# Whole shifted-window transformer block (norm, window attention, MLP, residual) as a five-engine raw program with hand-placed semaphores

A Trainium2 kernel in raw Bass, reviewed for correctness before it was run.

## The reference

~~~python
import numpy as np
import jax
import jax.numpy as jnp
def _softmax(x, axis=-1):
    return jax.nn.softmax(x, axis=axis)
def _gelu(x):
    return jax.nn.gelu(x, approximate=True)
def _silu(x):
    return jax.nn.silu(x)
def _sigmoid(x):
    return jax.nn.sigmoid(x)
def _layernorm(x, axis=-1, eps=1e-5):
    m = jnp.mean(x, axis=axis, keepdims=True)
    v = jnp.var(x, axis=axis, keepdims=True)
    return (x - m) / jnp.sqrt(v + eps)
def _scatter_add(tgt, idx, src, axis=0):
    return tgt.at[idx].add(src)
def _segment_sum(src, seg, n):
    return jax.ops.segment_sum(src, seg, n)
kernel_name = 'mk_conv_seq_d1_conv_nchw192_cba063'
def setup_inputs(seed: int = 0):
    np.random.seed(seed)
    _w = jnp.asarray
    def _rec_inputs():
        import jax
        import jax.numpy as jnp
        _gk = jax.random.key(seed)
        x = 7.572e-06 + 1 * jax.random.normal(jax.random.fold_in(_gk, 1), (16, 192, 56, 56), jnp.float32)
        return x
    x = _rec_inputs()
    def _L0_conv_setup():
        import jax, jax.numpy as jnp
        import numpy as np
        DIM = 192
        WIN = 7
        HEADS = 6
        SHIFT = 3
        HID = 4 * DIM
        def _ln(x, w, b, eps=1e-05):
            m = jnp.mean(x, axis=-1, keepdims=True)
            v = jnp.var(x, axis=-1, keepdims=True)
            return (x - m) * jax.lax.rsqrt(v + eps) * w + b
        key = jax.random.key(seed)
        ks = jax.random.split(key, 8)
        B, C, H, W = (16, DIM, 56, 56)
        s = lambda k, shape, fan: jax.random.normal(k, shape, jnp.float32) * (1.0 / np.sqrt(fan))
        return {'x': jax.random.normal(ks[0], (B, C, H, W), jnp.float32), 'norm1_w': jnp.ones((C,), jnp.float32), 'norm1_b': jnp.zeros((C,), jnp.float32), 'qkv_w': s(ks[1], (3 * C, C), C), 'qkv_b': jnp.zeros((3 * C,), jnp.float32), 'proj_w': s(ks[2], (C, C), C), 'proj_b': jnp.zeros((C,), jnp.float32), 'norm2_w': jnp.ones((C,), jnp.float32), 'norm2_b': jnp.zeros((C,), jnp.float32), 'fc1_w': s(ks[3], (HID, C), C), 'fc1_b': jnp.zeros((HID,), jnp.float32), 'fc2_w': s(ks[4], (C, HID), HID), 'fc2_b': jnp.zeros((C,), jnp.float32)}
    _L0_conv_all = _L0_conv_setup()
    _L0_conv_in = {k: v for k, v in _L0_conv_all.items() if k in ('norm1_w', 'norm1_b', 'qkv_w', 'qkv_b', 'proj_w', 'proj_b', 'norm2_w', 'norm2_b', 'fc1_w', 'fc1_b', 'fc2_w', 'fc2_b', )}
    del _L0_conv_all
    return {
        "x": x,
        "L0_conv_norm1_w": _L0_conv_in["norm1_w"],
        "L0_conv_norm1_b": _L0_conv_in["norm1_b"],
        "L0_conv_qkv_w": _L0_conv_in["qkv_w"],
        "L0_conv_qkv_b": _L0_conv_in["qkv_b"],
        "L0_conv_proj_w": _L0_conv_in["proj_w"],
        "L0_conv_proj_b": _L0_conv_in["proj_b"],
        "L0_conv_norm2_w": _L0_conv_in["norm2_w"],
        "L0_conv_norm2_b": _L0_conv_in["norm2_b"],
        "L0_conv_fc1_w": _L0_conv_in["fc1_w"],
        "L0_conv_fc1_b": _L0_conv_in["fc1_b"],
        "L0_conv_fc2_w": _L0_conv_in["fc2_w"],
        "L0_conv_fc2_b": _L0_conv_in["fc2_b"],
    }
def reference(x, L0_conv_norm1_w, L0_conv_norm1_b, L0_conv_qkv_w, L0_conv_qkv_b, L0_conv_proj_w, L0_conv_proj_b, L0_conv_norm2_w, L0_conv_norm2_b, L0_conv_fc1_w, L0_conv_fc1_b, L0_conv_fc2_w, L0_conv_fc2_b):
    import jax
    import jax.numpy as jnp
    def _L0_conv_ref(x, norm1_w, norm1_b, qkv_w, qkv_b, proj_w, proj_b, norm2_w, norm2_b, fc1_w, fc1_b, fc2_w, fc2_b):
        import jax, jax.numpy as jnp
        import numpy as np
        DIM = 192
        WIN = 7
        HEADS = 6
        SHIFT = 3
        HID = 4 * DIM
        def _ln(x, w, b, eps=1e-05):
            m = jnp.mean(x, axis=-1, keepdims=True)
            v = jnp.var(x, axis=-1, keepdims=True)
            return (x - m) * jax.lax.rsqrt(v + eps) * w + b
        B, C, H, W = x.shape
        shift = SHIFT if H > WIN and W > WIN else 0
        shortcut = x
        xl = jnp.transpose(x, (0, 2, 3, 1))
        xl = _ln(xl, norm1_w, norm1_b)
        if shift > 0:
            xl = jnp.roll(xl, shift=(-shift, -shift), axis=(1, 2))
        nH, nW = (H // WIN, W // WIN)
        xw = xl.reshape(B, nH, WIN, nW, WIN, C)
        xw = jnp.transpose(xw, (0, 1, 3, 2, 4, 5)).reshape(-1, WIN * WIN, C)
        Bw, N, _ = xw.shape
        dh = C // HEADS
        qkv = jnp.einsum('bnc,oc->bno', xw, qkv_w) + qkv_b
        qkv = qkv.reshape(Bw, N, 3, HEADS, dh)
        q, k, v = (qkv[:, :, 0], qkv[:, :, 1], qkv[:, :, 2])
        scale = dh ** (-0.5)
        attn = jnp.einsum('bnhd,bmhd->bhnm', q, k) * scale
        attn = jax.nn.softmax(attn, axis=-1)
        out = jnp.einsum('bhnm,bmhd->bnhd', attn, v).reshape(Bw, N, C)
        out = jnp.einsum('bnc,oc->bno', out, proj_w) + proj_b
        xl = out.reshape(B, nH, nW, WIN, WIN, C)
        xl = jnp.transpose(xl, (0, 1, 3, 2, 4, 5)).reshape(B, H, W, C)
        if shift > 0:
            xl = jnp.roll(xl, shift=(shift, shift), axis=(1, 2))
        xl = _ln(xl, norm2_w, norm2_b)
        h = jnp.einsum('bhwc,oc->bhwo', xl, fc1_w) + fc1_b
        h = jax.nn.gelu(h, approximate=False)
        h = jnp.einsum('bhwo,co->bhwc', h, fc2_w) + fc2_b
        return jnp.transpose(h, (0, 3, 1, 2)) + shortcut
    def _gn(v, G=32, eps=1e-5):
        B_, C_, H_, W_ = v.shape
        g = v.reshape(B_, G, C_ // G, H_, W_)
        m = jnp.mean(g, axis=(2, 3, 4), keepdims=True)
        s = jnp.var(g, axis=(2, 3, 4), keepdims=True)
        return ((g - m) / jnp.sqrt(s + eps)).reshape(v.shape)
    def _ln_c(v, eps=1e-6):
        m = jnp.mean(v, axis=1, keepdims=True)
        s = jnp.var(v, axis=1, keepdims=True)
        return (v - m) / jnp.sqrt(s + eps)
    def _ln_t(v, eps=1e-5):
        m = jnp.mean(v, axis=-1, keepdims=True)
        s = jnp.var(v, axis=-1, keepdims=True)
        return (v - m) / jnp.sqrt(s + eps)
    def _to_tokens(v):
        B_, C_, H_, W_ = v.shape
        return v.reshape(B_, C_, H_ * W_).transpose(0, 2, 1)
    def _from_tokens(t, like):
        B_, C_, H_, W_ = like.shape
        return t.transpose(0, 2, 1).reshape(B_, C_, H_, W_)
    x = _L0_conv_ref(x, L0_conv_norm1_w, L0_conv_norm1_b, L0_conv_qkv_w, L0_conv_qkv_b, L0_conv_proj_w, L0_conv_proj_b, L0_conv_norm2_w, L0_conv_norm2_b, L0_conv_fc1_w, L0_conv_fc1_b, L0_conv_fc2_w, L0_conv_fc2_b)
    return x
_drawn_inputs = setup_inputs
def setup_inputs(seed=0):
    import zlib
    import numpy as np
    out = dict(_drawn_inputs(seed))
    spreads = {'L0_conv_norm1_w': (1.0, 0.2),
     'L0_conv_norm1_b': (0.0, 0.1),
     'L0_conv_qkv_b': (0.0, 0.1),
     'L0_conv_proj_b': (0.0, 0.1),
     'L0_conv_norm2_w': (1.0, 0.2),
     'L0_conv_norm2_b': (0.0, 0.1),
     'L0_conv_fc1_b': (0.0, 0.1),
     'L0_conv_fc2_b': (0.0, 0.1)}
    factors = {}
    for name, (base, spread) in spreads.items():
        noise = np.random.default_rng([zlib.crc32(name.encode()), seed]).standard_normal(out[name].shape)
        drawn = base * np.exp(spread * noise) if base else spread * noise
        out[name] = jnp.asarray(drawn.astype(out[name].dtype))
    for name, factor in factors.items():
        out[name] = (out[name] * factor).astype(out[name].dtype)
    return out
~~~

## The kernel

A first version; none has passed the check yet.

The kernel runs the Swin block over 128 units, each one row of eight 7×7 windows, with x, attention and MLP kept on chip per unit. The MLP of unit s-1 is interleaved with the attention of unit s so that TensorE stays busy. Norm weights are folded into the qkv and fc1 weights, and the large products use float32r hi/lo splits to keep nearly fp32 accuracy. Four PSUM banks are recycled through 27 uses per unit by the counting semaphores `s_bank`, while `hid` and `yps` serve the MLP.

~~~python
import numpy as np
import concourse.bass as bass
from concourse import mybir
from contextlib import ExitStack
F32 = mybir.dt.float32
F32R = mybir.dt.float32r
ALU = mybir.AluOpType
ACT = mybir.ActivationFunctionType
AX = mybir.AxisListType
B, C, H, W = 16, 192, 56, 56
WIN, SHIFT, HEADS = 7, 3, 6
DH = C // HEADS
HID = 4 * C
N = WIN * WIN
NW = W // WIN
T = NW * N
UPB = H // WIN
UNITS = B * UPB
CM = 128
CR = C - CM
MT = HID // 128
PAIRS = NW // 2
TP = 2 * N
WP = 64
SP = WP + N
ROWS = [2, 2, 2, 1]
CHUNKS = [[W * r for r in ROWS], [TP] * PAIRS]
TM = max(CHUNKS[0])
SLOTS = 4
SCALE = float(DH) ** -0.5
EPS = 1e-5
PA = 4 * W - SHIFT
PB = T - SHIFT
SMALL = 16 * (12 + 6 + 4 + MT)
LOADS = 6
BANK_USES = [("ln1", 0, 0), ("ln1", 1, 1), ("xn1", 0, 2), ("xn1", 1, 3),
             ("qkv", 0, 0), ("qkv", 1, 1), ("qkv", 2, 2), ("qkv", 3, 3), ("qkv", 4, 0),
             ("vt", 0, 1), ("vt", 1, 2),
             ("s", 0, 0), ("s", 1, 1), ("s", 2, 2), ("s", 3, 3),
             ("pt", 0, 3), ("pt", 1, 0), ("o", 0, 1), ("o", 1, 2), ("pt", 2, 3), ("pt", 3, 0),
             ("proj", 0, 3), ("proj", 1, 0), ("ln2", 0, 1), ("ln2", 1, 2), ("xn2", 0, 0), ("xn2", 1, 3)]
BANK_OF = {(n, i): b for n, i, b in BANK_USES}
USES = [sum(1 for u in BANK_USES if u[2] == b) for b in range(4)]
USE_NO = {(n, i): sum(1 for u in BANK_USES[:k] if u[2] == b) for k, (n, i, b) in enumerate(BANK_USES)}
PARTS = [((4, 6), (0, 4)), ((0, 4), (0, 2)), ((0, 4), (2, 4))]
QKV_COLS = [(2 * C, CM), (2 * C + CM, CR), (0, CM), (C, CM), (CM, CR), (C + CM, CR)]
QKV_TILES = [(0, 128), (128, 64), (192, 128), (320, 128), (448, 128)]
def nth(unit, per_unit, i):
    return unit * per_unit + (i + 1)
def swin_block_program(nc, x, n1w, n1b, qkv_wt, qkv_b, proj_wt, proj_b, n2w, n2b,
                       fc1_wt, fc1_b, fc2_wt, fc2_b, out):
    ctx = ExitStack()
    with ctx:
        def sb(name, shape, dt=F32):
            return ctx.enter_context(nc.sbuf_tensor(name, shape, dt))
        def sem(name):
            return ctx.enter_context(nc.semaphore(name))
        ident = sb("ident", [128, 128])
        half = sb("half", [128, 2 * PAIRS])
        NQ, NF = 3 * C, HID
        wq = [sb(f"wq_{p}", [128, NQ], F32R) for p in ("mh", "ml", "rh", "rl")]
        wp = [sb(f"wp_{p}", [128, C], F32R) for p in ("mh", "ml", "rh", "rl")]
        w1 = [sb(f"w1_{p}", [128, NF], F32R) for p in ("mh", "ml", "rh", "rl")]
        w2h = sb("w2h", [128, MT, C], F32R)
        w2l = sb("w2l", [128, MT, CM], F32R)
        w2r = sb("w2r", [128, MT, 128], F32R)
        bq = sb("bq", [128, 5])
        bp = sb("bp", [128, 2])
        b1 = sb("b1", [128, MT])
        b2 = sb("b2", [128, 2])
        raw_m = sb("raw_m", [128, NF])
        raw_r = sb("raw_r", [128, NF])
        raw_2 = sb("raw_2", [128, MT, C])
        scl_m = sb("scl_m", [128, NF])
        scl_r = sb("scl_r", [128, NF])
        nwb = sb("nwb", [128, 8])
        xt = sb("xt", [128, SLOTS, 2, T])
        st = [sb(f"st{i}", [TM, PAIRS, 6]) for i in range(2)]
        mv = [sb(f"mv{i}", [TM, PAIRS, 2]) for i in range(2)]
        ve = [sb(f"ve{i}", [TM, PAIRS]) for i in range(2)]
        rs = [sb(f"rs{i}", [TM, PAIRS]) for i in range(2)]
        xn = sb("xn", [TM, PAIRS, C])
        x1 = [sb(f"x1_{p}", [128, T], F32R) for p in ("h", "l", "r")]
        x2 = [sb(f"x2_{p}", [128, T], F32R) for p in ("h", "l", "r")]
        qm = sb("qm", [128, T])
        km = sb("km", [128, T])
        qr = sb("qr", [CR, T])
        kr = sb("kr", [CR, T])
        vm = sb("vm", [128, NW, WP])
        vr = sb("vr", [CR, NW, WP])
        vbd = sb("vbd", [128, NW, 3, WP])
        pr = sb("pr", [SP, PAIRS, HEADS * WP])
        mx = sb("mx", [SP, HEADS, PAIRS])
        sm = sb("sm", [SP, HEADS, PAIRS])
        rc = sb("rc", [SP, HEADS, PAIRS])
        pt = sb("pt", [SP, 2, 3, 128])
        o = [sb(f"o_{p}", [128, T], F32R) for p in ("h", "l", "r")]
        pj = sb("pj", [128, 2, T])
        hf = sb("hf", [128, 2, T])
        hh = sb("hh", [128, 2, T], F32R)
        hl = sb("hl", [128, 2, T], F32R)
        yl = sb("yl", [CR, T])
        xr = sb("xr", [CR, T])
        att = ctx.enter_context(nc.psum_tensor("att", [128, 4, 512], F32))
        hid = [ctx.enter_context(nc.psum_tensor(f"hid{i}", [128, 512], F32)) for i in range(2)]
        yps = [ctx.enter_context(nc.psum_tensor(f"yps{i}", [128, 512], F32)) for i in range(2)]
        def bank(name, i):
            return att[:, BANK_OF[name, i], :]
        s_raw = [sem(f"raw_loaded_{i}") for i in range(4)]
        s_small = sem("small_loaded")
        s_id = sem("ident_made")
        s_zero = sem("pads_zeroed")
        s_scaled = sem("weights_scaled")
        s_split = sem("weights_split")
        s_rawfree = sem("raw_used_by_bias_products")
        s_bias_mm = sem("bias_products_done")
        s_bias = sem("biases_ready")
        s_x = [sem(f"x_loaded_{i}") for i in range(SLOTS)]
        s_st = [sem(f"out_stored_{i}") for i in range(SLOTS)]
        s_bank = [sem(f"att_bank_free_{i}") for i in range(4)]
        s_pe = {n: sem(f"pe_{n}") for n in ("ln1", "xn1", "qkv", "vt", "s", "pt", "o", "proj", "ln2", "xn2", "fc1", "fc2")}
        s_stats = [sem(f"bn_stats_done_{i}") for i in range(2)]
        s_mv = [sem(f"mean_var_done_{i}") for i in range(2)]
        s_ve = [sem(f"var_eps_done_{i}") for i in range(2)]
        s_rs = [sem(f"rstd_done_{i}") for i in range(2)]
        s_norm = [sem(f"normalised_{i}") for i in range(2)]
        s_hi = {n: sem(f"hi_{n}") for n in ("x1", "x2", "o")}
        s_lo = {n: sem(f"lo_{n}") for n in ("x1", "x2", "o")}
        s_qkv = sem("qkv_in_sbuf")
        s_vbd = sem("vbd_ready")
        s_mx = sem("row_max")
        s_sub = sem("max_subtracted")
        s_exp = sem("exp_done")
        s_sum = sem("row_sum")
        s_rec = sem("sum_reciprocal")
        s_prob = sem("probabilities")
        s_ptc = sem("pt_in_sbuf")
        s_pj = sem("proj_in_sbuf")
        s_gelu = sem("gelu_done")
        s_hh = sem("hidden_hi")
        s_hl = sem("hidden_lo")
        s_ylo = sem("y_rem_lo_copied")
        s_xr = sem("y_rem_residual")
        s_fin = sem("output_ready")
        xf = x.rearrange("b c h w -> b c (h w)")
        of = out.rearrange("b c h w -> b c (h w)")
        def runs(i):
            a = i * T + SHIFT * W + SHIFT
            b = (a + PA) % (H * W)
            return [(a, PA, 0), (b, PB - PA, PA), (a - SHIFT, SHIFT, PB)]
        def rows_by_window(ap, j):
            r0, n = sum(ROWS[:j]), ROWS[j]
            return ap.rearrange("p (w r c) -> p r w c", r=WIN, w=NW)[:, r0:r0 + n]
        def windows_by_row(ap, j):
            return ap.rearrange("p (r w c) -> p w r c", r=WIN, w=NW)[:, 2 * j:2 * j + 2]
        def probs(i):
            (h0, h1), (j0, j1) = PARTS[i]
            return pr.rearrange("p j (h m) -> p h j m", h=HEADS)[:, h0:h1, j0:j1, 0:N]
        def rows(t, i):
            (h0, h1), (j0, j1) = PARTS[i]
            return t[:, h0:h1, j0:j1]
        def five(ps, w, c0, m, act, n=T):
            wmh, wml, wrh, wrl = w
            xh, xl, xrr = act
            nc.tensor.matmul(ps, wmh[:, c0:c0 + m], xh[:, :], start=True, stop=False)
            nc.tensor.matmul(ps, wml[:, c0:c0 + m], xh[:, :], start=False, stop=False)
            nc.tensor.matmul(ps, wmh[:, c0:c0 + m], xl[:, :], start=False, stop=False)
            nc.tensor.matmul(ps, wrh[:, c0:c0 + m], xrr[:, :], start=False, stop=False)
            return nc.tensor.matmul(ps, wrl[:, c0:c0 + m], xrr[:, :], start=False, stop=True)
        block = ctx.enter_context(nc.Block())
        @block.sync
        def _(sp):
            def load(b, i):
                u = b * UPB + i
                slot = i % SLOTS
                if not (isinstance(u, int) and u < SLOTS):
                    sp.wait_ge(s_st[slot], (b * 2 + i // SLOTS) * (16 * LOADS))
                for px, n, at in runs(i):
                    sp.dma_start(xt[:, slot, 0, at:at + n], xf[b, 0:CM, px:px + n]).then_inc(s_x[slot], 16)
                    sp.dma_start(xt[0:CR, slot, 1, at:at + n], xf[b, CM:C, px:px + n]).then_inc(s_x[slot], 16)
            def store(b, i):
                slot = i % SLOTS
                sp.wait_ge(s_fin, b * (2 * UPB) + (2 * i + 2))
                for px, n, at in runs(i):
                    sp.dma_start(of[b, 0:CM, px:px + n], xt[:, slot, 0, at:at + n]).then_inc(s_st[slot], 16)
                    sp.dma_start(of[b, CM:C, px:px + n], xt[0:CR, slot, 1, at:at + n]).then_inc(s_st[slot], 16)
            for k, (vec, cols) in enumerate(((n1w, 0), (n1b, 2), (n2w, 4), (n2b, 6))):
                sp.dma_start(nwb[:, cols:cols + 1], vec[0:CM].rearrange("(p a) -> p a", a=1)).then_inc(s_small, 16)
                for h in range(2):
                    sp.dma_start(nwb[h * CR:(h + 1) * CR, cols + 1:cols + 2],
                                 vec[CM:C].rearrange("(p a) -> p a", a=1)).then_inc(s_small, 16)
            at = 0
            for c0, m in QKV_COLS:
                t, r = next((k, at - s) for k, (s, n) in enumerate(QKV_TILES) if s <= at < s + n)
                sp.dma_start(bq[r:r + m, t:t + 1], qkv_b[c0:c0 + m].rearrange("(p a) -> p a", a=1)).then_inc(s_small, 16)
                at += m
            for vec, dst in ((proj_b, bp), (fc2_b, b2)):
                sp.dma_start(dst[:, 0:1], vec[0:CM].rearrange("(p a) -> p a", a=1)).then_inc(s_small, 16)
                sp.dma_start(dst[0:CR, 1:2], vec[CM:C].rearrange("(p a) -> p a", a=1)).then_inc(s_small, 16)
            for m in range(MT):
                sp.dma_start(b1[:, m:m + 1], fc1_b[m * 128:(m + 1) * 128].rearrange("(p a) -> p a", a=1)).then_inc(s_small, 16)
            at = 0
            for c0, m in QKV_COLS:
                sp.dma_start(raw_m[:, at:at + m], qkv_wt[0:CM, c0:c0 + m]).then_inc(s_raw[0], 16)
                for h in range(2):
                    sp.dma_start(raw_r[h * CR:(h + 1) * CR, at:at + m], qkv_wt[CM:C, c0:c0 + m]).then_inc(s_raw[0], 16)
                at += m
            load(0, 0)
            load(0, 1)
            sp.dma_start(raw_2[:, :, :], fc2_wt.rearrange("(m p) n -> p m n", p=128)).then_inc(s_raw[3], 16)
            for n, (wt, cols) in enumerate(((proj_wt, C), (fc1_wt, NF))):
                sp.wait_ge(s_rawfree, n + 1)
                sp.dma_start(raw_m[:, 0:cols], wt[0:CM, :]).then_inc(s_raw[n + 1], 16)
                for h in range(2):
                    sp.dma_start(raw_r[h * CR:(h + 1) * CR, 0:cols], wt[CM:C, :]).then_inc(s_raw[n + 1], 16)
            def step(b, i):
                if i < UPB - 1:
                    load(b, i + 1)
                elif not (isinstance(b, int) and b == B - 1):
                    load(b + 1, 0)
                if i > 0:
                    store(b, i - 1)
                elif not (isinstance(b, int) and b == 0):
                    store(b - 1, UPB - 1)
            for i in range(1, UPB):
                step(0, i)
            with sp.Fori(1, B - 1) as b:
                for i in range(UPB):
                    step(b, i)
            for i in range(UPB):
                step(B - 1, i)
            store(B - 1, UPB - 1)
            for slot in range(SLOTS):
                sp.wait_ge(s_st[slot], 16 * LOADS * (UNITS // SLOTS))
        def steps(eng, attention_and_mlp, last_mlp):
            for k in range(SLOTS):
                attention_and_mlp(k, k, 0)
            with eng.Fori(1, UNITS // SLOTS) as it:
                for k in range(SLOTS):
                    attention_and_mlp(it * SLOTS + k, k, it)
            last_mlp(UNITS - 1, SLOTS - 1)
        @block.tensor
        def _(pe):
            pe.wait_ge(s_id, 2)
            pe.wait_ge(s_small, SMALL)
            def claim(name, i, s):
                b = BANK_OF[name, i]
                n = USE_NO[name, i]
                if not isinstance(s, int) or s * USES[b] + n > 0:
                    pe.wait_ge(s_bank[b], s * USES[b] + n)
            pe.wait_ge(s_raw[0], 16 * 18)
            for t, (c0, m) in enumerate(QKV_TILES):
                nc.tensor.matmul(hid[0][0:m, t:t + 1], raw_m[:, c0:c0 + m], nwb[:, 2:3], start=True, stop=False)
                last = nc.tensor.matmul(hid[0][0:m, t:t + 1], raw_r[0:CR, c0:c0 + m], nwb[0:CR, 3:4], start=False, stop=True)
            last.then_inc(s_bias_mm, 1)
            pe.wait_ge(s_raw[2], 16 * 3)
            for m in range(MT):
                nc.tensor.matmul(hid[1][:, m:m + 1], raw_m[:, m * 128:(m + 1) * 128], nwb[:, 6:7], start=True, stop=False)
                last = nc.tensor.matmul(hid[1][:, m:m + 1], raw_r[0:CR, m * 128:(m + 1) * 128], nwb[0:CR, 7:8], start=False, stop=True)
            last.then_inc(s_bias_mm, 1)
            pe.wait_ge(s_zero, 1)
            pe.wait_ge(s_split, 4)
            pe.wait_ge(s_bias, 2)
            def to_tokens(name, ln, s, tile_m, tile_r):
                for j, n in enumerate(CHUNKS[ln]):
                    c, cc = j // 2, j % 2
                    if cc == 0:
                        claim(name, c, s)
                    at = sum(CHUNKS[ln][:j])
                    ps = bank(name, c)[0:n, cc * C:(cc + 1) * C]
                    nc.tensor.transpose(ps[:, 0:CM], tile_m[:, at:at + n], ident[:, :])
                    last = nc.tensor.transpose(ps[:, CM:C], tile_r[:, at:at + n], ident[0:CR, 0:CR])
                    if cc == 1:
                        last.then_inc(s_pe[name], 1)
            def to_channels(name, ln, s, place):
                claim(name, 0, s)
                claim(name, 1, s)
                for g, (c0, m) in enumerate(((0, CM), (CM, CR))):
                    for j, n in enumerate(CHUNKS[ln]):
                        if g == 0:
                            pe.wait_ge(s_norm[ln], nth(s, PAIRS, j))
                        last = nc.tensor.transpose(place(bank(name, g)[0:m, 0:T], j), xn[0:n, j, c0:c0 + m], ident[0:n, 0:n])
                    last.then_inc(s_pe[name], 1)
            def fc1(v, m):
                if m == 0:
                    pe.wait_ge(s_lo["x2"], nth(v, 2, 1))
                if not isinstance(v, int) or MT * v + m >= 2:
                    pe.wait_ge(s_gelu, v * MT + (m - 1))
                five(hid[m % 2][:, 0:T], w1, m * 128, 128, x2).then_inc(s_pe["fc1"], 1)
            def fc2(v, m):
                pe.wait_ge(s_hl, nth(v, MT, m))
                if m == 0 and not (isinstance(v, int) and v == 0):
                    pe.wait_ge(s_fin, v * 2)
                a, z = m == 0, m == MT - 1
                b = m % 2
                ym, yr = yps[0][:, 0:T], yps[1][:, 0:T]
                nc.tensor.matmul(ym, w2h[:, m, 0:CM], hh[:, b, :], start=a, stop=False)
                nc.tensor.matmul(ym, w2l[:, m, :], hh[:, b, :], start=False, stop=False)
                nc.tensor.matmul(yr, w2r[:, m, :], hh[:, b, :], start=a, stop=z, skip_group_check=True)
                nc.tensor.matmul(ym, w2h[:, m, 0:CM], hl[:, b, :], start=False, stop=z)
                nc.tensor.matmul(yr[0:CR], w2h[:, m, CM:C], hl[:, b, :], start=False, stop=z,
                                 skip_group_check=True).then_inc(s_pe["fc2"], 1)
            def scores(s):
                for g in range(4):
                    claim("s", g, s)
                for w in range(NW):
                    j, wi = w // 2, w % 2
                    for h in range(HEADS):
                        q, k, g, at = (qm, km, h, N * j) if h < 4 else (qr, kr, h - 4, N * (PAIRS + j))
                        last = nc.tensor.matmul(att[WP * wi:WP * wi + N, g, at:at + N],
                                                q[DH * g:DH * g + DH, N * w:N * w + N],
                                                k[DH * g:DH * g + DH, N * w:N * w + N], start=True, stop=True)
                last.then_inc(s_pe["s"], 1)
            def probs_t(s, j):
                claim("pt", j, s)
                pe.wait_ge(s_prob, nth(s, 3, 1 + j // 2))
                for p in range(3):
                    last = nc.tensor.transpose(bank("pt", j)[0:SP, 128 * p:128 * p + SP],
                                               pr[:, j, 2 * WP * p:2 * WP * p + SP], ident[0:SP, 0:SP])
                last.then_inc(s_pe["pt"], 1)
            def weighted(s, j):
                if j == 0:
                    claim("o", 0, s)
                    claim("o", 1, s)
                pe.wait_ge(s_ptc, nth(s, PAIRS, j))
                for wi in range(2):
                    w = 2 * j + wi
                    for p in range(3):
                        ps = bank("o", p // 2)[WP * (p % 2):WP * (p % 2) + WP, N * w:N * w + N]
                        last = nc.tensor.matmul(ps, vbd[0:SP, w, p, :], pt[:, j % 2, p, WP * wi:WP * wi + N],
                                                start=True, stop=True)
                if j == PAIRS - 1:
                    last.then_inc(s_pe["o"], 1)
            def attention_and_mlp(s, k, it):
                v = s - 1
                mlp = not (isinstance(s, int) and s == 0)
                pe.wait_ge(s_x[k], (it + 1) * (16 * LOADS))
                to_tokens("ln1", 0, s, xt[:, k, 0, :], xt[0:CR, k, 1, :])
                if mlp:
                    fc1(v, 0)
                    fc1(v, 1)
                    fc2(v, 0)
                    fc1(v, 2)
                to_channels("xn1", 0, s, rows_by_window)
                if mlp:
                    fc2(v, 1)
                pe.wait_ge(s_lo["x1"], nth(s, 2, 1))
                for t, (c0, m) in enumerate(QKV_TILES):
                    claim("qkv", t, s)
                    five(bank("qkv", t)[0:m, 0:T], wq, c0, m, x1).then_inc(s_pe["qkv"], 1)
                pe.wait_ge(s_qkv, nth(s, 6, 1))
                for j in range(PAIRS):
                    c, cc = j // 2, j % 2
                    if cc == 0:
                        claim("vt", c, s)
                    ps = bank("vt", c)[:, cc * C:(cc + 1) * C]
                    for src, m, c0 in ((vm, CM, 0), (vr, CR, CM)):
                        pair = src[0:m, 2 * j:2 * j + 2, :].rearrange("p w n -> p (w n)")
                        last = nc.tensor.transpose(ps[:, c0:c0 + m], pair, ident[0:m, 0:m])
                    if cc == 1:
                        last.then_inc(s_pe["vt"], 1)
                pe.wait_ge(s_qkv, nth(s, 6, 5))
                scores(s)
                if mlp:
                    fc1(v, 3)
                    fc2(v, 2)
                    fc1(v, 4)
                probs_t(s, 0)
                probs_t(s, 1)
                pe.wait_ge(s_vbd, nth(s, 2, 1))
                weighted(s, 0)
                probs_t(s, 2)
                weighted(s, 1)
                probs_t(s, 3)
                weighted(s, 2)
                weighted(s, 3)
                if mlp:
                    fc2(v, 3)
                pe.wait_ge(s_lo["o"], nth(s, 2, 1))
                for t, (c0, m) in enumerate(((0, CM), (CM, CR))):
                    claim("proj", t, s)
                    five(bank("proj", t)[0:m, 0:T], wp, c0, m, o).then_inc(s_pe["proj"], 1)
                if mlp:
                    fc1(v, 5)
                pe.wait_ge(s_pj, nth(s, 2, 1))
                to_tokens("ln2", 1, s, pj[:, 0, :], pj[0:CR, 1, :])
                if mlp:
                    fc2(v, 4)
                    fc2(v, 5)
                to_channels("xn2", 1, s, windows_by_row)
            def last_mlp(v, k):
                fc1(v, 0)
                fc1(v, 1)
                for m in range(MT):
                    fc2(v, m)
                    if m + 2 < MT:
                        fc1(v, m + 2)
            steps(pe, attention_and_mlp, last_mlp)
        @block.scalar
        def _(act):
            act.wait_ge(s_zero, 1)
            act.wait_ge(s_bias, 2)
            def copy(dst, src, done):
                nc.scalar.activation(dst, src, ACT.Copy).then_inc(done, 1)
            def biased(dst, src, bias, done):
                return nc.scalar.activation(dst, src, ACT.Identity, bias=bias).then_inc(done, 1)
            def hi_parts(name, psname, dst, s, per, first):
                act.wait_ge(s_pe[psname], first)
                copy(dst[0][:, :], bank(psname, 0)[:, 0:T], s_hi[name])
                act.wait_ge(s_pe[psname], first + (per - 1))
                copy(dst[2][0:CR, :], bank(psname, 1)[0:CR, 0:T], s_hi[name])
            def gelu(v, m):
                act.wait_ge(s_pe["fc1"], nth(v, MT, m))
                if not isinstance(v, int) or MT * v + m >= 2:
                    act.wait_ge(s_hl, v * MT + (m - 1))
                nc.scalar.activation(hf[:, m % 2, :], hid[m % 2][:, 0:T], ACT.Gelu, bias=b1[:, m:m + 1]).then_inc(s_gelu, 1)
            def y_low(v):
                act.wait_ge(s_pe["fc2"], nth(v, MT, MT - 1))
                copy(yl[:, :], yps[1][CR:128, 0:T], s_ylo)
            def attention_and_mlp(s, k, it):
                v = s - 1
                mlp = not (isinstance(s, int) and s == 0)
                if mlp:
                    for m in range(3):
                        gelu(v, m)
                hi_parts("x1", "xn1", x1, s, 2, nth(s, 2, 0))
                outs = [[(vm[:, :, 0:N], 0, CM)], [(vr[:, :, 0:N], 0, CR)], [(qm[:, :], 0, CM)],
                        [(km[:, :], 0, CM)], [(qr[:, :], 0, CR), (kr[:, :], CR, CR)]]
                for t, parts in enumerate(outs):
                    act.wait_ge(s_pe["qkv"], nth(s, 5, t))
                    for dst, r, m in parts:
                        src = bank("qkv", t)[r:r + m, 0:T]
                        if t < 2:
                            src = src.rearrange("p (w n) -> p w n", w=NW)
                        last = biased(dst, src, bq[r:r + m, t:t + 1], s_qkv)
                    act.wait_ge(s_qkv, nth(s, 6, t + (t == 4)))
                    act.sem_inc(s_bank[BANK_OF["qkv", t]], 1)
                for i in range(3):
                    act.wait_ge(s_sub, nth(s, 3, i))
                    p = probs(i)
                    nc.scalar.activation(p, p, ACT.Exp, scale=SCALE).then_inc(s_exp, 1)
                if mlp:
                    gelu(v, 3)
                    gelu(v, 4)
                for j in range(PAIRS):
                    act.wait_ge(s_pe["pt"], nth(s, PAIRS, j))
                    src = bank("pt", j)[0:SP, 0:384].rearrange("p (a m) -> p a m", a=3)[:, :, 0:SP]
                    copy(pt[:, j % 2, :, 0:SP], src, s_ptc)
                    act.wait_ge(s_ptc, nth(s, PAIRS, j))
                    act.sem_inc(s_bank[BANK_OF["pt", j]], 1)
                act.wait_ge(s_pe["o"], nth(s, 1, 0))
                copy(o[0][:, :], bank("o", 0)[:, 0:T], s_hi["o"])
                copy(o[2][0:CR, :], bank("o", 1)[0:CR, 0:T], s_hi["o"])
                for t, m in enumerate((CM, CR)):
                    act.wait_ge(s_pe["proj"], nth(s, 2, t))
                    biased(pj[0:m, t, :], bank("proj", t)[0:m, 0:T], bp[0:m, t:t + 1], s_pj)
                    act.wait_ge(s_pj, nth(s, 2, t))
                    act.sem_inc(s_bank[BANK_OF["proj", t]], 1)
                if mlp:
                    gelu(v, 5)
                    y_low(v)
                hi_parts("x2", "xn2", x2, s, 2, nth(s, 2, 0))
            def last_mlp(v, k):
                for m in range(MT):
                    gelu(v, m)
                y_low(v)
            steps(act, attention_and_mlp, last_mlp)
        @block.vector
        def _(dve):
            for t in (vm, vr, vbd, pr, pt, mv[0], mv[1]):
                nc.vector.memset(t[:], 0.0)
            nc.vector.memset(att[:, :, :], 0.0).then_inc(s_zero, 1)
            scaled = split = 0
            dve.wait_ge(s_small, SMALL)
            for n, (w, cols, nw) in enumerate(((wq, NQ, 0), (wp, C, None), (w1, NF, 4))):
                dve.wait_ge(s_raw[n], 16 * (18 if n == 0 else 3))
                sm_, sr_ = raw_m, raw_r
                if nw is not None:
                    if n:
                        dve.wait_ge(s_split, n)
                    nc.vector.tensor_scalar(scl_m[:, 0:cols], raw_m[:, 0:cols], nwb[:, nw:nw + 1], None, ALU.mult).then_inc(s_scaled, 1)
                    nc.vector.tensor_scalar(scl_r[:, 0:cols], raw_r[:, 0:cols], nwb[:, nw + 1:nw + 2], None, ALU.mult).then_inc(s_scaled, 1)
                    scaled += 2
                    dve.wait_ge(s_scaled, scaled)
                    sm_, sr_ = scl_m, scl_r
                nc.vector.tensor_copy(w[0][:, :], sm_[:, 0:cols]).then_inc(s_scaled, 1)
                nc.vector.tensor_copy(w[2][:, :], sr_[:, 0:cols]).then_inc(s_scaled, 1)
                scaled += 2
                dve.wait_ge(s_scaled, scaled)
                nc.vector.tensor_tensor(w[1][:, :], sm_[:, 0:cols], w[0][:, :].bitcast(F32), ALU.subtract)
                nc.vector.tensor_tensor(w[3][:, :], sr_[:, 0:cols], w[2][:, :].bitcast(F32), ALU.subtract).then_inc(s_split, 1)
                if n < 2:
                    if n == 0:
                        dve.wait_ge(s_bias_mm, 1)
                    dve.wait_ge(s_split, n + 1)
                    dve.sem_inc(s_rawfree, 1)
            dve.wait_ge(s_raw[3], 16)
            nc.vector.tensor_copy(w2h[:, :, :], raw_2[:, :, :]).then_inc(s_scaled, 1)
            nc.vector.tensor_copy(w2r[:, :, 0:CR], raw_2[:, :, CM:C]).then_inc(s_scaled, 1)
            dve.wait_ge(s_scaled, scaled + 2)
            nc.vector.tensor_tensor(w2l[:, :, :], raw_2[:, :, 0:CM], w2h[:, :, 0:CM].bitcast(F32), ALU.subtract)
            nc.vector.tensor_tensor(w2r[:, :, CR:128], raw_2[:, :, CM:C], w2r[:, :, 0:CR].bitcast(F32), ALU.subtract).then_inc(s_split, 1)
            dve.wait_ge(s_bias_mm, 1)
            for t, (c0, m) in enumerate(QKV_TILES):
                last = nc.vector.tensor_tensor(bq[0:m, t:t + 1], bq[0:m, t:t + 1], hid[0][0:m, t:t + 1], ALU.add)
            last.then_inc(s_bias, 1)
            dve.wait_ge(s_bias_mm, 2)
            nc.vector.tensor_tensor(b1[:, :], b1[:, :], hid[1][:, 0:MT], ALU.add).then_inc(s_bias, 1)
            def free(name, i, ins):
                ins.then_inc(s_bank[BANK_OF[name, i]], 1)
            def norm_stats(ln, name, s):
                for j, n in enumerate(CHUNKS[ln]):
                    c, cc = j // 2, j % 2
                    if cc == 0:
                        dve.wait_ge(s_pe[name], nth(s, 2, c))
                    nc.vector.bn_stats(st[ln][0:n, j, :], bank(name, c)[0:n, cc * C:(cc + 1) * C]).then_inc(s_stats[ln], 1)
                for j, n in enumerate(CHUNKS[ln]):
                    dve.wait_ge(s_stats[ln], nth(s, PAIRS, j))
                    nc.vector.bn_aggr(mv[ln][0:n, j, :], st[ln][0:n, j, :]).then_inc(s_mv[ln], 1)
            def normalise(ln, name, s):
                dve.wait_ge(s_rs[ln], nth(s, 1, 0))
                for j, n in enumerate(CHUNKS[ln]):
                    c, cc = j // 2, j % 2
                    nc.vector.tensor_scalar(xn[0:n, j, :], bank(name, c)[0:n, cc * C:(cc + 1) * C], mv[ln][0:n, j, 0:1],
                                            rs[ln][0:n, j:j + 1], ALU.subtract, ALU.mult).then_inc(s_norm[ln], 1)
                    if cc == 1:
                        dve.wait_ge(s_norm[ln], nth(s, PAIRS, j))
                        dve.sem_inc(s_bank[BANK_OF[name, c]], 1)
            def lo_parts(name, psname, dst, s):
                dve.wait_ge(s_hi[name], nth(s, 2, 0))
                nc.vector.tensor_tensor(dst[1][:, :], bank(psname, 0)[:, 0:T], dst[0][:, :].bitcast(F32), ALU.subtract).then_inc(s_lo[name], 1)
                dve.wait_ge(s_hi[name], nth(s, 2, 1))
                nc.vector.tensor_tensor(dst[2][CR:128, :], bank(psname, 1)[0:CR, 0:T], dst[2][0:CR, :].bitcast(F32), ALU.subtract).then_inc(s_lo[name], 1)
                for i in range(2):
                    dve.wait_ge(s_lo[name], nth(s, 2, i))
                    dve.sem_inc(s_bank[BANK_OF[psname, i]], 1)
            def hidden_split(v, m):
                dve.wait_ge(s_gelu, nth(v, MT, m))
                if not isinstance(v, int) or MT * v + m >= 2:
                    dve.wait_ge(s_pe["fc2"], v * MT + (m - 1))
                nc.vector.tensor_copy(hh[:, m % 2, :], hf[:, m % 2, :]).then_inc(s_hh, 1)
                dve.wait_ge(s_hh, nth(v, MT, m))
                nc.vector.tensor_tensor(hl[:, m % 2, :], hf[:, m % 2, :], hh[:, m % 2, :].bitcast(F32), ALU.subtract).then_inc(s_hl, 1)
            def finish(v, k):
                dve.wait_ge(s_pe["fc2"], nth(v, MT, MT - 1))
                nc.vector.scalar_tensor_tensor(out=xt[:, k, 0, :], in0=yps[0][:, 0:T], scalar=b2[:, 0:1],
                                               in1=xt[:, k, 0, :], op0=ALU.add, op1=ALU.add).then_inc(s_fin, 1)
                dve.wait_ge(s_xr, nth(v, 1, 0))
                nc.vector.scalar_tensor_tensor(out=xt[0:CR, k, 1, :], in0=yps[1][0:CR, 0:T], scalar=b2[0:CR, 1:2],
                                               in1=xr[:, :], op0=ALU.add, op1=ALU.add).then_inc(s_fin, 1)
            def shift(s, i):
                (h0, h1), (j0, j1) = PARTS[i]
                if i == 0:
                    dve.wait_ge(s_pe["s"], nth(s, 1, 0))
                at = N * PAIRS * (h0 // 4)
                sc = att[0:SP, h0 % 4:h0 % 4 + h1 - h0, at:at + N * PAIRS].rearrange("p g (j m) -> p g j m", m=N)[:, :, j0:j1, :]
                nc.vector.reduce_max(rows(mx, i), sc, AX.X).then_inc(s_mx, 1)
                dve.wait_ge(s_mx, nth(s, 3, i))
                most = rows(mx, i).unsqueeze(3).to_broadcast([SP, h1 - h0, j1 - j0, N])
                nc.vector.tensor_tensor(probs(i), sc, most, ALU.subtract).then_inc(s_sub, 1)
                if i == 2:
                    dve.wait_ge(s_sub, nth(s, 3, 2))
                    for g in range(4):
                        dve.sem_inc(s_bank[g], 1)
            def sums(s, i):
                dve.wait_ge(s_exp, nth(s, 3, i))
                nc.vector.reduce_sum(rows(sm, i), probs(i), AX.X).then_inc(s_sum, 1)
                dve.wait_ge(s_sum, nth(s, 3, i))
                nc.vector.reciprocal(rows(rc, i), rows(sm, i)).then_inc(s_rec, 1)
            def v_blocks(s, c):
                dve.wait_ge(s_pe["vt"], nth(s, 2, c))
                src = bank("vt", c)[:, 0:2 * C].rearrange("p (j a d) -> p j a d", j=2, a=3)
                dst = vbd[:, 4 * c:4 * c + 4, :, :].rearrange("p (j w) a d -> p w j a d", w=2)
                for wi in range(2):
                    for e in range(2):
                        last = nc.vector.tensor_copy(dst[WP * e:WP * e + WP, wi, :, :, DH * e:DH * e + DH],
                                                     src[WP * wi:WP * wi + WP, :, :, DH * e:DH * e + DH])
                last.then_inc(s_vbd, 1)
                dve.wait_ge(s_vbd, nth(s, 2, c))
                dve.sem_inc(s_bank[BANK_OF["vt", c]], 1)
            def attention_and_mlp(s, k, it):
                v = s - 1
                mlp = not (isinstance(s, int) and s == 0)
                norm_stats(0, "ln1", s)
                if mlp:
                    hidden_split(v, 0)
                normalise(0, "ln1", s)
                if mlp:
                    hidden_split(v, 1)
                    hidden_split(v, 2)
                lo_parts("x1", "xn1", x1, s)
                for c in range(2):
                    v_blocks(s, c)
                shift(s, 0)
                shift(s, 1)
                sums(s, 0)
                shift(s, 2)
                sums(s, 1)
                sums(s, 2)
                if mlp:
                    hidden_split(v, 3)
                    hidden_split(v, 4)
                lo_parts("o", "o", o, s)
                norm_stats(1, "ln2", s)
                normalise(1, "ln2", s)
                if mlp:
                    hidden_split(v, 5)
                    finish(v, (k - 1) % SLOTS)
                lo_parts("x2", "xn2", x2, s)
            def last_mlp(v, k):
                for m in range(MT):
                    hidden_split(v, m)
                finish(v, k)
            steps(dve, attention_and_mlp, last_mlp)
        @block.gpsimd
        def _(pool):
            nc.gpsimd.memset(ident[:, :], 0.0).then_inc(s_id, 1)
            nc.gpsimd.memset(half[:, :], -0.5).then_inc(s_ve[0], 1)
            pool.wait_ge(s_id, 1)
            nc.gpsimd.affine_select(out=ident[:, :], in_=ident[:, :], compare_op=ALU.not_equal, fill=1.0,
                                    base=0, pattern=[[-1, 128]], channel_multiplier=1).then_inc(s_id, 1)
            pool.wait_ge(s_ve[0], 1)
            def rstd(ln, s):
                pool.wait_ge(s_mv[ln], nth(s, PAIRS, PAIRS - 1))
                n = max(CHUNKS[ln])
                nc.gpsimd.tensor_scalar(ve[ln][0:n, :], mv[ln][0:n, :, 1], EPS, None, ALU.add).then_inc(s_ve[ln], 1)
                pool.wait_ge(s_ve[ln], nth(s, 1, 0) + (ln == 0))
                nc.gpsimd.tensor_tensor(rs[ln][0:n, :], ve[ln][0:n, :], half[0:n, 0:PAIRS], ALU.pow).then_inc(s_rs[ln], 1)
            def residual(v, k):
                pool.wait_ge(s_ylo, nth(v, 1, 0))
                nc.gpsimd.tensor_tensor(xr[:, :], yl[:, :], xt[0:CR, k, 1, :], ALU.add).then_inc(s_xr, 1)
            def attention_and_mlp(s, k, it):
                rstd(0, s)
                for i in range(3):
                    pool.wait_ge(s_rec, nth(s, 3, i))
                    (h0, h1), (j0, j1) = PARTS[i]
                    each = rows(rc, i).unsqueeze(3).to_broadcast([SP, h1 - h0, j1 - j0, N])
                    nc.gpsimd.tensor_tensor(probs(i), probs(i), each, ALU.mult).then_inc(s_prob, 1)
                rstd(1, s)
                if not (isinstance(s, int) and s == 0):
                    residual(s - 1, (k - 1) % SLOTS)
            def last_mlp(v, k):
                residual(v, k)
            steps(pool, attention_and_mlp, last_mlp)
def kernel(x, L0_conv_norm1_w, L0_conv_norm1_b, L0_conv_qkv_w, L0_conv_qkv_b, L0_conv_proj_w, L0_conv_proj_b,
           L0_conv_norm2_w, L0_conv_norm2_b, L0_conv_fc1_w, L0_conv_fc1_b, L0_conv_fc2_w, L0_conv_fc2_b):
    import concourse.bacc as bacc
    from concourse.bass_utils import run_bass_kernel_spmd
    given = {
        "x": x, "norm1_w": L0_conv_norm1_w, "norm1_b": L0_conv_norm1_b,
        "qkv_wt": np.asarray(L0_conv_qkv_w).T, "qkv_b": L0_conv_qkv_b,
        "proj_wt": np.asarray(L0_conv_proj_w).T, "proj_b": L0_conv_proj_b,
        "norm2_w": L0_conv_norm2_w, "norm2_b": L0_conv_norm2_b,
        "fc1_wt": np.asarray(L0_conv_fc1_w).T, "fc1_b": L0_conv_fc1_b,
        "fc2_wt": np.asarray(L0_conv_fc2_w).T, "fc2_b": L0_conv_fc2_b,
    }
    nc = bacc.Bacc("TRN2", target_bir_lowering=False, num_devices=1)
    arrays, args = {}, []
    for name, a in given.items():
        a = np.ascontiguousarray(a)
        arrays[f"in_{name}"] = a
        args.append(nc.dram_tensor(f"in_{name}", a.shape, mybir.dt.from_np(a.dtype), kind="ExternalInput").ap())
    args.append(nc.dram_tensor("out", (B, C, H, W), F32, kind="ExternalOutput").ap())
    swin_block_program(nc, *args)
    return run_bass_kernel_spmd(nc, [arrays], core_ids=[0]).results[0]["out"]
~~~

## The check

The check is the build for the chip, then a run in the instruction-level simulator with its race detector on. The run must end, and the outputs must be finite and agree with the reference within bounds. The ways it can end:

A. it passes
B. a data race: two accesses to the same memory (SBUF, PSUM or DRAM) that nothing orders, a PSUM bank conflict among them
C. a semaphore race: a wait that different increments can meet, or an increment or clear that is not ordered with a wait and can change what the wait sees
D. deadlock or hang: instructions wait on each other for ever, whether the build finds the cycle, the simulator stops, or the run times out
E. NaN or inf turns up in an output or on the way
F. wrong values: finite, but they differ from the reference by more than the check allows
G. a read of memory that was never written or still holds another tile's data, or an access out of bounds
H. the build refuses the kernel: no space, an operand or instruction that the hardware rules do not allow, or a check of the builder such as low-precision accumulation
I. the chip stops the program with an error

## The review, before the run

**Bank recycling.** Uses per unit are 8, 6, 6 and 7 for banks 0 to 3, 27 in all.
- Each use has one release: `normalise` for ln1/ln2, `lo_parts` for xn1/o/xn2, ACT for qkv/pt/proj, `v_blocks` for vt, and `shift` part 2 for all four score banks.
- `claim` waits for `s * USES[b] + n`, and PE's claim order per bank matches `BANK_USES`.
- A release can only follow its own claim, so increments from ACT and DVE on one semaphore are ordered through PE.
- Each `sem_inc` follows a wait on the reader's completion.
- DVE reads a bank for the lo part only after `s_hi`, so ACT and DVE never share a bank at one time.

**MLP ring.**
- `fc1(v,m)` waits `s_gelu >= 6v+m-1`, which is gelu(m-2).
- `gelu` waits `s_hl >= 6v+m-1`, and `hidden_split` waits `s_pe["fc2"] >= 6v+m-1`. These protect `hid`, `hf` and `hh/hl`, each two deep.
- `yps`, `yl` and `xr` are protected by `pe.wait_ge(s_fin, v * 2)`.

**Deadlock.** The doubtful waits were followed in order.
- fc2(v,0) needs hidden_split(0), which comes before `normalise` on DVE.
- fc2(v,2) needs hidden_split(2), done before `lo_parts("x1")`.
- gelu(3) and gelu(4) follow the exps, and their fc1 calls are issued before `probs_t(0)`.
- fc2(v,5) needs hidden_split(5) after `normalise(1)`, which needs only ln2. No cycle was found.

**Loads and stores.**
- Slot reuse waits `(2b + i//4) * 96`, equal to six DMAs of 16 per earlier use. The final value is 3072.
- Unit 7's first run starts at 2915 and ends at 3136 exactly. The second starts at 0 with 168 pixels, and the last three pixels come from a-3.
- The flat roll permutes tokens inside the last window only. Attention has no mask or position bias, and the store uses the same runs, so this is harmless.

**Setup.** Small loads are 12+6+4+6 = 28 and qkv loads are 18. `s_split` reaches 4, `s_bias` 2 and `s_scaled` 12. `raw_m` is reloaded only after `s_rawfree`, which follows the bias product and the split.

**Layouts.**
- `rows_by_window` and `windows_by_row` are inverse orders.
- `vbd` window 4c+2j+wi matches w = 2j+wi.
- Head-pair channels are 64p, matching the o rows.
- qkv tile 4 splits into qr and kr at row 64.
- Score matmuls use row tile g only with bank g. That meets the rule in the Trainium skill's "PSUM — Partial Sum Buffer" that different row tiles must not write one bank together.

**Uninitialised reads.**
- Score rows 49–63 are stale but finite, because `att` is zeroed first. They end in query columns that `weighted` never reads.
- Pads of `pr`, `vm`, `vr` and `vbd` are zeroed and never overwritten with data.
- `mv[0]` is zeroed for the 56-token chunk.

**Space.** SBUF is about 125 KB per partition, and PSUM is exactly eight banks.

**Shared buffers.** `xn` serves both norms. DVE writes it again only after `s_pe["ln2"]`, or the next `s_pe["ln1"]`, which PE raises after the transposes that read it. `pt` slot j%2 is rewritten after `probs_t(j)`, which PE issues after weighted(j-2).

**Numerics.** The max is subtracted before exp with SCALE. The split drops only the lo·lo term for the main channels, and fc2 likewise. Variance is biased, as in the reference.

**Least trusted.** Legality comes first: `ALU.pow` as a GpSimd `tensor_tensor`, and the transpose outputs of shape [m, 2, 8, 7] from `place(...)`. Three free dims fit the instruction, but a shape check could object. Second is the interleaved regions of `pr`: ACT works on heads 4–5 while DVE writes heads 0–3. The bytes are disjoint, so only a detector working on bounding ranges would object.

Chances: A 0.64, B 0.08, C 0.03, D 0.04, E 0.02, F 0.06, G 0.02, H 0.10, I 0.01.

Forecast: A.

## The result

The version passed the check.

## Why

The pass fits a design in which each shared place has an ordering chain. No run with a part left out is shown, so the slips below are readings of the code, not run.

**Attention banks.** `claim` waits on `s_bank[b]` for `s * USES[b] + n`, with 8, 6, 6 and 7 uses per unit. Each use has exactly one release. Every release follows a wait on its reader, for example `dve.wait_ge(s_norm[ln], nth(s, PAIRS, j))` before its `sem_inc`. ACT and DVE both increment these semaphores, but a later release needs a later claim by PE, so increments cannot stand in for each other. A missing release would stall a later claim, and an extra one would let PE overwrite a bank still being read.

**ACT and DVE on one bank.** `lo_parts` waits `s_hi`, so its DVE read follows the ACT read of the same bank. At the end of the MLP, ACT copies from `yps[1]` while DVE may read `yps[0]`. DVE's read of `yps[1]` waits `s_xr`, which follows `s_ylo`. DVE needs that wait to read `xr`. The two reads of `yps[1]` lie on partitions 64 to 127 and 0 to 63, which are different quadrants of the bank, so they would not conflict at the level of bank and quadrant; whether the simulator would object to them together was not run.

**Single buffers under the overlapped MLP.** `x2` has one copy. `fc1(v, 5)` is issued on PE before `to_channels("xn2", 1, s, windows_by_row)`, whose increment lets ACT rewrite `x2`. A second chain guards it too: `gelu(v, 5)`, which waits for `fc1(v, 5)`, stands before `hi_parts("x2", ...)` in ACT's program, so moving `fc1(v, 5)` behind `to_channels` would not by itself let ACT overwrite its operand. With `fc2(v, 5)` left where it is, that move would instead leave PE waiting on `s_hl` for ever. `yps`, `yl` and `xr` are protected by `pe.wait_ge(s_fin, v * 2)`.

**The two-deep ring.** `fc1` waits `s_gelu` at 6v+m-1, which is the gelu two steps back. `gelu` waits likewise on `s_hl`, and `hidden_split` on `s_pe["fc2"]`. A target higher by one would demand the immediately preceding step. Lower by one, it would permit reuse one step early.

**Score tiles.** Heads h and h+4 share row tile g and bank g, so among the score matmuls different row tiles never write one bank.

**Stray rows.** Rows 49 to 63 of the score banks are read by DVE but not written by `scores`. The qkv products of the same unit write these rows in all four banks, over all 392 score columns, before `scores` runs, so they hold finite values on every unit, the first included; the memset of `att` is not what makes them finite. Subtracting the row maximum keeps exp at most 1, and each row sum is at least 1. The zeroed pads of `pr`, `vm` and `vr` keep the padding in the weighted product at zero. Without the memsets of `pr`, `vm` and `vr` the simulator's NaN fill would be read.

**Short chunk.** `CHUNKS[0]` ends in 56 tokens, but `rstd` reads 112 rows of `mv[0]`. The memset of `mv[0]` covers the rest.

**Roll.** The last run loads pixels a-3 to a-1. Window 7 therefore holds the right set of tokens in another order, which unmasked attention permits, and `store` uses the same `runs(i)`.

**Numerics.** The float32r operands are split so that only the lo·lo term is dropped for the main channels and in fc2. The remainder inputs of `five` keep all four terms, because `x1`, `x2` and `o` stack hi and lo on 128 partitions.

The builder accepted `ALU.pow` on GpSimd and the transposes into [m, rows, 8, 7] views. The evidence gives no error margin, and it does not show whether a plain single-pass float32r product would also have met the bounds.

## On a chip

The simulator pass does not show how float32r products or the Gelu table behave on silicon, and nothing shown gives their chip accuracy. Some Vector results, such as the first of the two subtractions before `s_split`, are announced only by a later instruction's increment, and the code relies on in-order completion there. The Trainium skill's "VectorE: DVE Perf Modes" warns that program order alone does not make a same-engine read after a write safe. Here another engine waits on the later instruction, which is a different case, and nothing shown settles it for a chip.

## The review in hindsight

The forecast was right. The deciding steps were the bank ledger (27 uses, one release each, shared increments ordered through PE) and the walk through the MLP waits in each engine's order. Both were worked with numbers that the code bears out. The two legality doubts, `ALU.pow` and the outputs of `place(...)`, were sensibly left open, and the build accepted them.

Two places were closed too thinly. The review called the stray score rows finite "because `att` is zeroed first". The memset is not the reason: in every unit, the first included, the qkv products write those rows in all four banks before the scores, and it is the subtracted maximum that keeps exp and the reciprocal bounded. The single-copy `x2` was not traced at all, although overlapping unit s-1's MLP with unit s's attention makes it one of the tighter buffers. The place of `fc1(v, 5)` before `to_channels("xn2", ...)` settles it, and so does the place of `gelu(v, 5)` before `hi_parts("x2", ...)` on ACT.

## What to carry to other kernels

When several uses rotate through a few PSUM banks under counting semaphores, list the uses per bank, match each to one release, and check that increments from different engines cannot arrive out of turn. When one unit's tail overlaps the next unit's head, check every single-copy buffer for its last reader in program order before the event that permits its next write. Where padded or unwritten rows are read, follow them to the last consumer and find what keeps them finite on every trip, not only the first. Row tiles that may run together should write different banks.
